# A change to a kernel

A Trainium2 kernel in raw Bass. Each change is traced through the code before it is run; then its result is given, and at the end why.

## The inputs

The reference program's inputs, by name, type and shape:

~~~text
x: float32 [16, 128, 160]
ctx_2048: float32 [16, 128, 256]
fside_S_0: float32 [128]
L0_xattn_W_q: float32 [160, 160]
L0_xattn_W_k: float32 [256, 160]
L0_xattn_W_v: float32 [256, 160]
L0_xattn_W_k_ip: float32 [256, 160]
L0_xattn_W_v_ip: float32 [256, 160]
L0_xattn_W_out: float32 [160, 160]
L0_xattn_b_out: float32 [160]
~~~

## The kernel

This version passes the check below. Parts that the changes do not touch are left out, as marked.

~~~python
from contextlib import ExitStack
import concourse.bass as bass
from concourse import mybir
F32 = mybir.dt.float32
F32R = mybir.dt.float32r
ALU = mybir.AluOpType
ACT = mybir.ActivationFunctionType
AX_X = mybir.AxisListType.X
B, S, C = 16, 128, 160
H, D = 20, 8
T, NIP, E = 124, 4, 256
TOK = T + NIP
EC = E // 128
CH = C // 2
CR = CH + 1
WIN = NIP + TOK
ROWS = 4 * D
HG = 4
G = H // HG
# ... lines 20 to 22 left out
TAIL = 3
LAST = B - TAIL
# ... lines 25 to 30 left out
def xattn_program(nc, xT, xn, ctxT, ipT, ipn, smask, wq, wk, wv, wkip, wvip, wout, ident, hmask, k_d, q_d, vip_d, out):
    with ExitStack() as ctx:
# ... lines 33 to 38 left out
        wq_sb = sb("wq_sb", [CH, 2, C])
        wq_scaled = sb("wq_scaled", [CH, 2, C])
        wk_sb = sb("wk_sb", [128, EC, C])
        wv_sb = sb("wv_sb", [128, EC, C])
        wkip_sb = sb("wkip_sb", [128, EC, C])
        wvip_sb = sb("wvip_sb", [128, EC, C])
        wout_sb = sb("wout_sb", [CR, 2, C])
        ident_sb = sb("ident_sb", [128, 128])
        smask_sb = sb("smask_sb", [S, 1])
        hmask_sb = sb("hmask_sb", [CH, 2, H])
        vipT_sb = sb("vipT_sb", [CH, 2, TAIL, NIP])
        vspread = sb("vspread", [CH, TAIL, 2, H * NIP])
        vw_sb = sb("vw_sb", [CH, TAIL, C])
        tailT = [sb(f"tailT{k}", [CR, 3, S]) for k in range(TAIL)]
# ... lines 53 to 66 left out
        ipT_sb = sb("ipT_sb", [128, EC, B * NIP])
# ... lines 68 to 71 left out
        ipunitT = sb("ipunitT", [128, EC, B * NIP])
        kip_split = sb("kip_split", [CH, 2, 2, B * NIP], F32R)
        vip_sb = sb("vip_sb", [B * NIP, C])
        xT_sb = two(sb, "xT_sb", [CH, 2, S])
        xn_sb = two(sb, "xn_sb", [S, C])
        ctxT_sb = two(sb, "ctxT_sb", [128, EC, WIN])
        g_stage = sb("g_stage", [TOK, WIN])
        v_stage = sb("v_stage", [T, C])
        kq_split = sb("kq_split", [CH, 4, 2, TOK], F32R)
        q_stack = two(sb, "q_stack", [128, G, S], F32R)
        k_diag = two(sb, "k_diag", [128, G, HG, TOK], F32R)
        main_rhs = two(sb, "main_rhs", [TOK, NPAIR, RW])
# ... lines 84 to 113 left out
        out_sb = two(sb, "out_sb", [S, C])
# ... lines 115 to 118 left out
        main_ps = two(bank, "main_ps")
        pa = bank("pa")
        pb = bank("pb")
# ... lines 122 to 128 left out
        s_wvip_in = sem("s_wvip_in")
        s_const_in = sem("s_const_in")
        s_vip_out = sem("s_vip_out")
        s_ctx_in = two(sem, "s_ctx_in")
        s_xT_in = two(sem, "s_xT_in")
        s_xn_in = two(sem, "s_xn_in")
        s_vrep_in = two(sem, "s_vrep_in")
        s_kst = sem("s_kst")
        s_qst = sem("s_qst")
# ... lines 138 to 140 left out
        s_store = two(sem, "s_store")
        s_hmask_in = sem("s_hmask_in")
        s_wout_in = sem("s_wout_in")
        s_tail_xn_in = sem("s_tail_xn_in")
        s_tail_store = sem("s_tail_store")
        s_vipT_mm = sem("s_vipT_mm")
        s_vipT = sem("s_vipT")
        s_vspread = sem("s_vspread")
        s_vw_mm = sem("s_vw_mm")
        s_vw = sem("s_vw")
        s_tail_tr = sem("s_tail_tr")
        s_tail_T = sem("s_tail_T")
        s_tail_mm = sem("s_tail_mm")
# ... lines 154 to 166 left out
        s_ipunitT = sem("s_ipunitT")
# ... lines 168 to 173 left out
        s_kq_mm = sem("s_kq_mm")
        s_gv_mm = sem("s_gv_mm")
        s_scores = sem("s_scores")
# ... lines 177 to 182 left out
        s_hi = sem("s_hi")
        s_exp = sem("s_exp")
        s_probsT = sem("s_probsT")
        s_ipexp = sem("s_ipexp")
        s_lo = sem("s_lo")
        s_kcol = sem("s_kcol")
# ... lines 189 to 195 left out
        s_final = sem("s_final")
        s_ipcol = sem("s_ipcol")
# ... lines 198 to 215 left out
        def has(w, lag=0, ahead=0):
            return w is None or 0 <= w - lag + ahead < B
        def has_group(w, g, lag):
            return w is None or 0 <= G * w + g - lag < G * B
        def wait(eng, s, value):
            if isinstance(value, int) and value <= 0:
                return
            eng.wait_ge(s, value)
        def ip_output(eng, b, p, i):
# ... lines 225 to 228 left out
            eng.tensor_tensor(ip_prod[:, :, :, :], vrep[n][:, :, :, :],
                               ip_probs[:, :, :].rearrange("s h m -> s m h").unsqueeze(3).broadcast_to([S, NIP, H, D]),
                               ALU.mult).then_inc(s_ipout, 1)
            r = ip_prod[:, :, :, :].rearrange("s m h d -> s m (h d)")
            wait(eng, s_ipout, 3 * (b - 3) + 1)
            eng.tensor_tensor(ip_half[:, :, :], r[:, 0:2, :], r[:, 2:4, :], ALU.add).then_inc(s_ipout, 1)
            wait(eng, s_ipout, 3 * (b - 3) + 2)
            wait(eng, s_attn, b - 3)
            eng.tensor_tensor(ip_out[:, :], ip_half[:, 0, :], ip_half[:, 1, :], ALU.add).then_inc(s_ipout, 1)
        def store_k(eng, n):
            for x in range(2):
                src = kq_split[:, x, :, :].rearrange("p a t -> p (a t)").bitcast(F32)
                eng.dma_start(k_d[n, x * CH:(x + 1) * CH, :, :],
                              src.unsqueeze(1).broadcast_to([CH, 2, 2 * TOK])).then_inc(s_kst, 16)
        def store_q(eng, n):
            for x in range(2):
                for a in range(2):
                    eng.dma_start(q_d[n, x * CH:(x + 1) * CH, :, a * S:(a + 1) * S],
                                  kq_split[:, 2 + x, :, :].bitcast(F32)).then_inc(s_qst, 16)
        def stacked_rows(dram, n, j, rows):
            return bass.AP(dram.tensor, dram.offset + n * G * HG * ROWS * TOK + j * ROWS * TOK,
                           [[TOK, rows], [HG * ROWS * TOK, G], [1, TOK]])
        def load_k(sp, n):
            for j in range(HG):
                sp.dma_start(k_diag[n][ROWS * j:ROWS * (j + 1), :, j, :].bitcast(F32),
                             stacked_rows(k_d, n, j, ROWS)).then_inc(s_kd[n], 16)
        def load_q(sp, n):
            sp.dma_start(q_stack[n][:, :, :].bitcast(F32), stacked_rows(q_d, n, 0, HG * ROWS)).then_inc(s_qd[n], 16)
        @block.sync
        def _(sp):
            sp.dma_start(ctxT_sb[0][:, :, NIP:TOK], ctxT[0]).then_inc(s_ctx_in[0], 16)
            sp.dma_start(ipT_sb[:, :, :], ipT).then_inc(s_ipT_in, 16)
            sp.dma_start(wkip_sb[:, :, :], wkip).then_inc(s_wkip_in, 16)
            sp.dma_start(xT_sb[0][:, :, :], xT[0]).then_inc(s_xT_in[0], 16)
# ... lines 263 to 265 left out
            sp.wait_ge(s_kcol, 1)
            store_k(sp, 0)
            sp.dma_start(ctxT_sb[1][:, :, NIP:TOK], ctxT[1]).then_inc(s_ctx_in[1], 16)
            sp.dma_start(xT_sb[1][:, :, :], xT[1]).then_inc(s_xT_in[1], 16)
            sp.wait_ge(s_zeros[0], 1)
            sp.wait_ge(s_kst, 32)
            load_k(sp, 0)
            sp.wait_ge(s_gstage, 1)
            sp.dma_start(main_rhs[0][:, :, D + 1:D + 1 + WIN],
                         g_stage[:, :].unsqueeze(1).broadcast_to([TOK, NPAIR, WIN])).then_inc(s_grep[0], 16)
# ... lines 276 to 299 stand in the diff
                    wait(sp, s_final, b - 3)
                    sp.dma_start(xn_sb[p][:, :], xn[b - 2]).then_inc(s_xn_in[p], 16)
                    if w is None or w - 2 < LAST:
                        wait(sp, s_ipout, 3 * (b - 4) + 1)
                        sp.dma_start(vrep[p][:, :, :, :].rearrange("s m h d -> s (m h d)"),
# ... lines 305 to 314 stand in the diff
            windows(sp, window)
            sp.dma_start(tail_xn[:, :], xn[B - 1]).then_inc(s_tail_xn_in, 16)
            sp.wait_ge(s_final, LAST)
            sp.dma_start(xn_sb[0][:, :], xn[B - 2]).then_inc(s_xn_in[0], 16)
            sp.wait_ge(s_final, LAST + 1)
            sp.dma_start(out[LAST], out_sb[1][:, :]).then_inc(s_store[1], 16)
            sp.wait_ge(s_final, LAST + 2)
            sp.dma_start(out[LAST + 1], out_sb[0][:, :]).then_inc(s_store[0], 16)
            sp.wait_ge(s_final, LAST + 3)
            sp.dma_start(out[LAST + 2], tail_out[:, :]).then_inc(s_tail_store, 16)
            sp.wait_ge(s_store[0], 16 * (B // 2))
            sp.wait_ge(s_store[1], 16 * (B // 2 - 1))
            sp.wait_ge(s_tail_store, 16)
        @block.gpsimd
        def _(pool):
# ... lines 330 to 333 left out
            for n in range(2):
                pool.memset(bass.AP(main_rhs[n], D, [[NPAIR * RW, TOK], [RW, NPAIR], [RW - 2 * D - 1, 2]]), 1.0)
            for k in range(TAIL):
                pool.memset(tailT[k][:, :, :], 1.0)
            pool.memset(oT[:, :, :], 1.0).then_inc(s_fill, 1)
            def ip_columns(b, p):
                cols = bass.AP(ctxT_sb[p], 0, [[EC * WIN, 128], [WIN, EC], [TOK, 2], [1, NIP]])
                src = ipunitT[:, :, bass.ds(b * NIP, NIP)].unsqueeze(2).broadcast_to([128, EC, 2, NIP])
                pool.tensor_copy(cols, src).then_inc(s_ipcol, 1)
            def k_columns(b):
                pool.tensor_copy(kq_split[:, 0:2, :, T:TOK].bitcast(F32),
                                 kip_split[:, :, :, bass.ds(b * NIP, NIP)].bitcast(F32)).then_inc(s_kcol, 1)
# ... lines 346 to 349 left out
            pool.wait_ge(s_lo, 1)
            k_columns(0)
            pool.wait_ge(s_ipunitT, 1)
            for b in range(2):
                ip_columns(b, b)
            def v_columns(n, vst, mains):
                wait(pool, s_vstage, vst)
                wait(pool, s_main, mains)
                r = main_rhs[n]
                vs = v_stage[:, :].rearrange("t (r a d) -> t r a d", a=2, d=D)
                ones = one[0:T, 0:1].unsqueeze(2).broadcast_to([T, NPAIR, D])
# ... lines 361 to 379 stand in the diff
                                       per_head(rnorm, NIP), ALU.mult).then_inc(s_fuse, 1)
                    wait(pool, s_fuse, 2 * (b - 2) + 1)
                    wait(pool, s_ipstage, b - 1)
                    pool.tensor_tensor(fused[:, :, :], fused[:, :, :], ip_stage[:, :, :], ALU.add).then_inc(s_fuse, 1)
                if has(w, lag=3):
                    ip_output(pool, b, p, i)
                if has(w, lag=2):
                    wait(pool, s_attn, b - 3)
                    pool.tensor_tensor(text[p][:, :].rearrange("s (r a d) -> s r a d", a=2, d=D), v_sum,
                                       per_head(rden, D), ALU.mult).then_inc(s_text, 1)
                if has(w, lag=1):
                    wait(pool, s_max, G * b)
# ... lines 392 to 403 stand in the diff
                                       ipmax[:, :].unsqueeze(2).broadcast_to([S, H, NIP]), ALU.subtract).then_inc(s_centred, 1)
                if has(w, lag=2):
                    wait(pool, s_ipexp, b - 1)
                    pool.tensor_tensor(ip_exp_half[:, :, :], ip_exp[:, :, 0:2], ip_exp[:, :, 2:4], ALU.add).then_inc(s_ipsum, 1)
                    wait(pool, s_ipsum, 2 * (b - 2) + 1)
# ... lines 409 to 414 stand in the diff
                    wait(pool, s_rip, b - 1)
                    pool.tensor_tensor(rip_masked[:, :], rip[:, :], smask_sb[:, 0:1].broadcast_to([S, H]),
                                       ALU.mult).then_inc(s_ipprobs, 1)
                    wait(pool, s_ipprobs, 2 * (b - 2) + 1)
                    wait(pool, s_ipout, 3 * (b - 3) + 1)
                    pool.tensor_tensor(ip_probs[:, :, :], ip_exp[:, :, :],
                                       rip_masked[:, :].unsqueeze(2).broadcast_to([S, H, NIP]), ALU.mult).then_inc(s_ipprobs, 1)
# ... lines 422 to 427 stand in the diff
            pool.tensor_tensor(fused[:, :, :].rearrange("s (r a) m -> s r a m", a=2), num,
                               per_head(rnorm, NIP), ALU.mult).then_inc(s_fuse, 1)
            pool.wait_ge(s_fuse, 2 * (B - 2) + 1)
            pool.wait_ge(s_ipstage, B - 1)
            pool.tensor_tensor(fused[:, :, :], fused[:, :, :], ip_stage[:, :, :], ALU.add).then_inc(s_fuse, 1)
# ... lines 433 to 437 left out
        def _(act):
# ... lines 439 to 441 left out
            act.activation(wq_scaled[:, :, :], wq_sb[:, :, :], ACT.Copy, scale=SCALE).then_inc(s_wq, 1)
            act.wait_ge(s_kq_mm, 1)
            act.activation(kq_split[:, 0:2, 0, 0:T], pb[0:CH, 0:2 * TOK].rearrange("p (x t) -> p x t", t=TOK)[:, :, 0:T],
                           ACT.Copy).then_inc(s_hi, 1)
            act.wait_ge(s_kip_mm, 1)
            act.activation(kip_split[:, :, 0, :], probsT_ps[0][0:CH, 0:2 * B * NIP].rearrange("p (x t) -> p x t", x=2),
                           ACT.Copy).then_inc(s_kiphi, 1)
            act.wait_ge(s_kq_mm, 2)
            act.activation(kq_split[:, 2:4, 0, :], score_ps[1][0:CH, 0:2 * S].rearrange("p (x t) -> p x t", x=2),
                           ACT.Copy).then_inc(s_hi, 1)
            def gv_stage():
                act.activation(g_stage[0:T, :], pa[0:T, 0:WIN], ACT.Copy).then_inc(s_gstage, 1)
            def v_stages():
                act.activation(v_stage[:, :], pa[0:T, WIN:WIN + C], ACT.Copy).then_inc(s_vstage, 1)
            act.wait_ge(s_lo, 2)
            store_q(act, 0)
            act.wait_ge(s_fill, 2)
            act.wait_ge(s_gv_mm, 1)
            gv_stage()
            v_stages()
            act.wait_ge(s_qst, 64)
# ... lines 463 to 468 stand in the diff
                act.activation(probsT[tp][:, :, :].rearrange("t h s -> t (h s)"), probsT_ps[tp][0:T, :],
                               ACT.Copy).then_inc(s_probsT, 1)
            def window(b, p, i, w):
                n = 1 - p
# ... lines 473 to 487 stand in the diff
                        gv_stage()
                        wait(act, s_vcopy, b + 1)
                        v_stages()
                    if has_group(w, g, 2):
                        transposed(grp - 2, (p * G + g) % 2)
                    if g == 2 and has(w, lag=2):
# ... lines 494 to 496 left out
                    if has(w):
                        act.wait_ge(s_max, grp + 1)
                        for j in range(HG):
                            h = HG * g + j
                            last = act.activation(probs[p][:, h, :], score_ps[(p * G + g) % 2][:, j * TOK:j * TOK + T],
# ... lines 502 to 504 left out
            def turned(k, lo, hi, bank):
                act.activation(tailT[k][0:CH, lo:hi, :], bank[0:CH, lo * S:hi * S].rearrange("c (a s) -> c a s", s=S),
                               ACT.Copy).then_inc(s_tail_T, 1)
            transposed(B * G - 2, 0)
            act.wait_ge(s_tail_tr, 1)
            turned(0, 0, 3, pa)
            transposed(B * G - 1, 1)
            for k in range(2):
# ... lines 513 to 518 stand in the diff
                    turned(2, 0, 2, score_ps[1])
                act.wait_ge(s_tail_tr, 4 + k)
                turned(1 + k, 2, 3, score_ps[k])
        @block.vector
        def _(dve):
            dve.memset(k_diag[0][:, :, :, :].bitcast(F32), 0.0).then_inc(s_zeros[0], 1)
            dve.wait_ge(s_ipn_in, 16)
            dve.tensor_tensor_reduce(ip_junk[:, :], ip_sb[:, :], ip_sb[:, :], 1.0, 0.0, ALU.mult, ALU.add,
# ... lines 527 to 529 left out
            dve.wait_ge(s_hi, 1)
            dve.tensor_tensor(kq_split[:, 0:2, 1, 0:T], pb[0:CH, 0:2 * TOK].rearrange("p (x t) -> p x t", t=TOK)[:, :, 0:T],
                              kq_split[:, 0:2, 0, 0:T], ALU.subtract).then_inc(s_lo, 1)
            dve.wait_ge(s_kiphi, 1)
            dve.tensor_tensor(kip_split[:, :, 1, :], probsT_ps[0][0:CH, 0:2 * B * NIP].rearrange("p (x t) -> p x t", x=2),
                              kip_split[:, :, 0, :], ALU.subtract).then_inc(s_kip, 1)
            dve.wait_ge(s_iprn, 1)
            dve.tensor_scalar(ipunit[:, :], ip_sb[:, :], ip_ss[:, 2:3], 0.5, ALU.mult, ALU.mult).then_inc(s_ipunit, 1)
            dve.wait_ge(s_hi, 2)
            dve.tensor_tensor(kq_split[:, 2:4, 1, :], score_ps[1][0:CH, 0:2 * S].rearrange("p (x t) -> p x t", x=2),
                              kq_split[:, 2:4, 0, :], ALU.subtract).then_inc(s_lo, 1)
# ... lines 541 to 549 stand in the diff
                least, denom, kept = tiles
                def paired(t):
                    return t[:, heads].rearrange("s (r a) -> s r a", a=2)
                den = bass.AP(small[n], NIP + PG * g0 * SMALL, [[NPAIR * SMALL, S], [SMALL, PG * (g1 - g0)], [2 * D + 1, 2]])
                dve.scalar_tensor_tensor(out=paired(least), in0=den, scalar=EPS2, in1=den, op0=ALU.mult,
                                         op1=ALU.mult).then_inc(count, 1)
# ... lines 556 to 561 stand in the diff
                if gg == 0:
                    wait(dve, s_text, b - 1)
                for r in range(PG):
                    pair = (b * G + g - 4) * PG + r
                    wait(dve, s_norm, pair - 1)
                    wait(dve, s_main, pair + 1)
                    for a in range(2):
                        h = HG * gg + 2 * r + a
                        u = main_ps[r][:, a * (T + SMALL):a * (T + SMALL) + T]
                        dve.tensor_tensor_reduce(junk[:, 2 * r + a, :], u, probs[wb][:, h, :], 1.0, 0.0, ALU.mult,
                                                 ALU.add, norm2[wb][:, h:h + 1])
                    dve.tensor_copy(small[wb][:, PG * gg + r, :], main_ps[r][:, T:T + SMALL]).then_inc(s_norm, 1)
            def window(b, p, i, w):
                n = 1 - p
                for g in range(G):
                    grp = b * G + g
                    if g == 3 and has(w, lag=3):
# ... lines 579 to 581 left out
                        dve.tensor_tensor(attn_out[:, :], ip_out[:, :], text[n][:, :], ALU.add).then_inc(s_attn, 1)
                    if g == 4 and has(w, lag=2):
# ... lines 584 to 586 left out
                    if g == 4 and has(w, lag=1):
                        wait(dve, s_norm, NPAIR * b)
                        wait(dve, s_text, b - 1)
                        wait(dve, s_rnorm, b - 1)
                        stats(b, n, 0, G, (guard, rden, clamped), s_stats, 3 * (b - 1))
                    if g == 4 and has(w, lag=3):
                        wait(dve, s_final_mm, b - 2)
# ... lines 594 to 603 stand in the diff
                        wait(dve, s_fuse, 2 * (b - 1))
                        dve.tensor_reduce(ipmax[:, :], fused[:, :, :], AX_X, ALU.max).then_inc(s_ipmax, 1)
                    if g == 3 and has(w, lag=3):
                        wait(dve, s_oT_tr, b - 2)
                        wait(dve, s_final_mm, b - 3)
                        dve.tensor_copy(oT[0:CH, :, :].rearrange("c a s -> c (a s)"), pa[0:CH, 0:2 * S]).then_inc(s_oT, 1)
                    if has(w):
                        wait(dve, s_scores, grp + 1)
                        if g == 0:
                            wait(dve, s_ipstage, b - 1)
                        sc = score_ps[(p * G + g) % 2][:, :].rearrange("s (h t) -> s h t", t=TOK)
                        dve.tensor_copy(ip_score[p][:, HG * g:HG * g + HG, :], sc[:, :, T:TOK])
                        dve.tensor_reduce(negmax[p][:, HG * g:HG * g + HG], sc[:, :, 0:T], AX_X, ALU.max,
                                          negate=True).then_inc(s_max, 1)
# ... lines 618 to 623 stand in the diff
                v_sum = bass.AP(small[n], NIP + 1, [[NPAIR * SMALL, S], [SMALL, NPAIR], [D, 2], [1, D]])
                per = denom[:, :].rearrange("s (r a) -> s r a", a=2).unsqueeze(3).broadcast_to([S, NPAIR, 2, D])
                dve.tensor_tensor(dst[:, :].rearrange("s (r a d) -> s r a d", a=2, d=D), v_sum, per,
                                  ALU.mult).then_inc(s_tail_text, 1)
            def over_image_tokens(k):
                dve.wait_ge(s_tail_exp, k + 1)
                dve.tensor_reduce(tail_sum[:, :], tail_exp[k][:, :, :], AX_X, ALU.add).then_inc(s_tail_chain, 1)
                dve.wait_ge(s_tail_chain, 2 * k + 1)
                dve.reciprocal(tail_rip[:, :], tail_sum[:, :]).then_inc(s_tail_chain, 1)
                dve.wait_ge(s_tail_chain, 2 * k + 2)
                dve.scalar_tensor_tensor(out=tail_probs[k][:, :, :], in0=tail_exp[k][:, :, :], scalar=smask_sb[:, 0:1],
                                         in1=tail_rip[:, :].unsqueeze(2).broadcast_to([S, H, NIP]), op0=ALU.mult,
                                         op1=ALU.mult).then_inc(s_tail_probs, 1)
# ... lines 637 to 644 left out
            dve.tensor_tensor(tail_centred[0][:, :, :], fused[:, :, :],
                              ipmax[:, :].unsqueeze(2).broadcast_to([S, H, NIP]), ALU.subtract).then_inc(s_tail_centred, 1)
            norms(B, 0, 3)
            dve.wait_ge(s_norm, NPAIR * B)
            stats(B, 1, PARTED, G, tiles, s_tail_stats, 3)
            dve.wait_ge(s_attn, LAST)
            text_out(0, text[0], rden)
            dve.wait_ge(s_tail_stats, 6)
# ... lines 653 to 662 stand in the diff
            dve.tensor_tensor(tail_fused[:, :, :].rearrange("s (r a) m -> s r a m", a=2), num, per,
                              ALU.mult).then_inc(s_fuse, 1)
            dve.wait_ge(s_fuse, 2 * (B - 1) + 1)
            dve.tensor_tensor(tail_fused[:, :, :], tail_fused[:, :, :], ip_score[1][:, :, :], ALU.add).then_inc(s_fuse, 1)
            dve.wait_ge(s_fuse, 2 * B)
            dve.tensor_reduce(tail_max[:, :], tail_fused[:, :, :], AX_X, ALU.max).then_inc(s_ipmax, 1)
# ... lines 669 to 679 stand in the diff
        @block.tensor
        def _(pe):
            def project_k(bank, n, width):
                for x in range(2):
                    for c in range(EC):
                        mm = pe.matmul(bank[0:CH, x * TOK:x * TOK + width], wk_sb[:, c, x * CH:(x + 1) * CH],
                                       ctxT_sb[n][:, c, NIP:NIP + width], start=(c == 0), stop=(c == EC - 1))
                return mm
            def project_q(bank, lo, n):
                for x in range(2):
                    for c in range(2):
                        mm = pe.matmul(bank[0:CH, lo + x * S:lo + (x + 1) * S], wq_scaled[:, c, x * CH:(x + 1) * CH],
                                       xT_sb[n][:, c, :], start=(c == 0), stop=(c == 1))
                return mm
            def gram_and_v(n):
                for lo, width, r in ((0, WIN, ctxT_sb[n]), (WIN, C, wv_sb)):
                    for c in range(EC):
                        mm = pe.matmul(pa[0:T, lo:lo + width], ctxT_sb[n][:, c, NIP:TOK], r[:, c, :],
                                       start=(c == 0), stop=(c == EC - 1))
                return mm
            pe.wait_ge(s_ctx_in[0], 16)
            pe.wait_ge(s_wk_in, 16)
            project_k(pb, 0, T).then_inc(s_kq_mm, 1)
            pe.wait_ge(s_ipT_in, 16)
            pe.wait_ge(s_wkip_in, 16)
            for x in range(2):
                for c in range(EC):
                    mm = pe.matmul(probsT_ps[0][0:CH, x * B * NIP:(x + 1) * B * NIP], wkip_sb[:, c, x * CH:(x + 1) * CH],
                                   ipT_sb[:, c, :], start=(c == 0), stop=(c == EC - 1))
            mm.then_inc(s_kip_mm, 1)
            pe.wait_ge(s_xT_in[0], 16)
            pe.wait_ge(s_wq, 1)
            project_q(score_ps[1], 0, 0).then_inc(s_kq_mm, 1)
            pe.wait_ge(s_ident_in, 16)
            pe.wait_ge(s_ipunit, 1)
            for c in range(EC):
                mm = pe.transpose(main_ps[1][:, c * B * NIP:(c + 1) * B * NIP], ipunit[:, c * 128:(c + 1) * 128],
                                  ident_sb[0:B * NIP, 0:B * NIP])
            mm.then_inc(s_ipunit_T, 1)
# ... lines 719 to 745 stand in the diff
                wait(pe, s_exp, (b * G + g) - 1)
                wait(pe, s_probsT, (b * G + g) - 3)
                for j in range(HG):
                    mm = pe.transpose(probsT_ps[tp][0:T, j * S:(j + 1) * S], probs[tb][:, HG * tg + j, :],
                                      ident_sb[:, :])
                mm.then_inc(s_transp, 1)
            def mains(b, p, i, g, w):
                mg, mb = (g - 3) % G, (p if g >= 3 else 1 - p)
                mp = (p * G + g - 3) % 2
                if mg == 0:
                    wait(pe, s_grep[mb], 16 * (i + 1))
# ... lines 757 to 763 stand in the diff
                    wait(pe, s_norm, pair - 1)
                    blk = main_rhs[mb][0:T, PG * mg + r, :]
                    pe.matmul(main_ps[r][:, 0:MAIN], probsT[mp][:, 2 * r, :], blk[:, RW - MAIN:RW],
                              start=True, stop=True)
                    pe.matmul(main_ps[r][:, MAIN:2 * MAIN], probsT[mp][:, 2 * r + 1, :], blk[:, 0:MAIN],
                              start=True, stop=True).then_inc(s_main, 1)
            def window(b, p, i, w):
                n = 1 - p
                for g in range(G):
                    grp = b * G + g
                    if g == 3 and has(w, lag=3):
                        wait(pe, s_attn, b - 2)
                        if has(w, ahead=1):
                            wait(pe, s_vstage, b + 2)
                        wait(pe, s_final, b - 3)
                        for c in range(2):
                            mm = pe.transpose(pa[0:CH, c * S:(c + 1) * S], attn_out[:, c * CH:(c + 1) * CH], ident_sb[:, :])
                        mm.then_inc(s_oT_tr, 1)
                    if has(w):
# ... lines 783 to 785 left out
                        wait(pe, s_exp, grp - 1)
                        pe.matmul(score_ps[(p * G + g) % 2][:, :], q_stack[p][:, g, :],
                                  k_diag[p][:, g, :, :].rearrange("r h t -> r (h t)"), start=True,
                                  stop=True).then_inc(s_scores, 1)
# ... lines 790 to 808 stand in the diff
                        wait(pe, s_lo, b + 3)
                        project_k(pb, p, TOK)
                        project_q(pb, 2 * TOK, p).then_inc(s_kq_mm, 1)
                    if g == 1 and has(w) and has(w, ahead=1):
                        wait(pe, s_final, b - 3)
                        wait(pe, s_vstage, b + 1)
                        gram_and_v(n).then_inc(s_gv_mm, 1)
            windows(pe, window)
            def turn_text(k, src, bank):
                for x in range(2):
                    mm = pe.transpose(bank[0:CH, x * S:(x + 1) * S], src[:, x * CH:(x + 1) * CH], ident_sb[:, :])
                return mm
            def turn_probs(src, bank):
                return pe.transpose(bank[0:H * NIP, 2 * S:3 * S], src[:, :, :].rearrange("s h m -> s (h m)"), ident_sb[:, :])
            def project_text(k, bank):
                for x in range(2):
                    pe.matmul(bank[:, 0:C], tailT[k][:, x, :], wout_sb[:, x, :], start=(x == 0), stop=False)
            def project_probs(k, bank):
                return pe.matmul(bank[:, 0:C], tailT[k][0:H * NIP, 2, :], vw_sb[:, k, :], start=False, stop=True)
            transposes(B, 0, 0)
            pe.wait_ge(s_text, LAST + 1)
            pe.wait_ge(s_ipprobs, 2 * (LAST + 1))
            pe.wait_ge(s_final, LAST)
            turn_text(0, text[1], pa)
            turn_probs(ip_probs, pa).then_inc(s_tail_tr, 1)
# ... lines 834 to 847 stand in the diff
            pe.wait_ge(s_probsT, B * G)
            project_text(1, probsT_ps[0])
            pe.wait_ge(s_tail_T, 3)
            project_text(2, probsT_ps[1])
            pe.wait_ge(s_tail_T, 4)
            project_probs(1, probsT_ps[0]).then_inc(s_tail_mm, 1)
            pe.wait_ge(s_tail_probs, 2)
            turn_probs(tail_probs[1], score_ps[1]).then_inc(s_tail_tr, 1)
            pe.wait_ge(s_tail_T, 5)
            project_probs(2, probsT_ps[1]).then_inc(s_tail_mm, 1)
def kernel(x, ctx_2048, fside_S_0, L0_xattn_W_q, L0_xattn_W_k, L0_xattn_W_v, L0_xattn_W_k_ip, L0_xattn_W_v_ip,
# ... lines 859 to 869 left out
    wout_rows = np.zeros((CH + 1, 2, C), np.float32)
    wout_rows[:CH] = chunks(wout, 2)
    wout_rows[CH, 1] = np.asarray(L0_xattn_b_out)
    ip = np.ascontiguousarray(cx[:, T:].reshape(B * NIP, E))
    arrays = {
        "xT": np.ascontiguousarray(x.reshape(B, S, 2, CH).transpose(0, 3, 2, 1)),
        "xn": np.ascontiguousarray(x),
        "ctxT": np.ascontiguousarray(cx[:, :T].reshape(B, T, EC, 128).transpose(0, 3, 2, 1)),
        "ipT": np.ascontiguousarray(ip.reshape(B * NIP, EC, 128).transpose(2, 1, 0)),
# ... lines 879 to 881 left out
        "wk": chunks(wk, EC),
        "wv": chunks(wv_swapped, EC),
        "wkip": chunks(wkip, EC),
        "wvip": chunks(wvip, EC),
        "wout": wout_rows,
        "ident": np.eye(128, dtype=np.float32),
        "hmask": np.ascontiguousarray(np.repeat(np.eye(H, dtype=np.float32), D, axis=0).reshape(2, CH, H).transpose(1, 0, 2)),
# ... lines 889 to 892 left out
    k_d = nc.dram_tensor("k_d", (2, C, 2, 2 * TOK), F32, kind="Internal").ap()
# ... lines 894 to 899 left out
~~~

## The check

Each version is built for the chip and then run in the instruction-level simulator with its race detector on. The run must end, and the outputs must be finite and agree with the reference within bounds. A version can fail by a data race, a semaphore race, a deadlock, NaN or inf, wrong values, a read of memory that it has not written, or a refusal by the build. The simulator fills memory that was never written with NaN and refuses most reads of bytes that still belong to an earlier tile.

## Change 1, to the kernel above

~~~diff
--- before.py
+++ after.py
@@ -276,24 +276,19 @@
             sp.dma_start(wvip_sb[:, :, :], wvip).then_inc(s_wvip_in, 16)
             sp.dma_start(smask_sb[:, :], smask).then_inc(s_const_in, 16)
             sp.wait_ge(s_zeros[1], 1)
+            sp.wait_ge(s_kcol, 2)
+            store_k(sp, 1)
+            store_q(sp, 1)
             def window(b, p, i, w):
                 n = 1 - p
                 if w == 1:
                     sp.wait_ge(s_vip, 1)
                     sp.dma_start(vip_d, vip_sb[:, :]).then_inc(s_vip_out, 16)
-                if has(w) and has(w, ahead=1):
-                    wait(sp, s_kcol, b + 2)
-                    store_k(sp, n)
-                    store_q(sp, n)
                 if has(w) and has(w, ahead=2):
                     wait(sp, s_gv_mm, b + 1)
                     sp.dma_start(ctxT_sb[p][:, :, NIP:TOK], ctxT[b + 2]).then_inc(s_ctx_in[p], 16)
+                    wait(sp, s_scores, G * b)
                     sp.dma_start(xT_sb[p][:, :, :], xT[b + 2]).then_inc(s_xT_in[p], 16)
-                if has(w) and has(w, ahead=1):
-                    wait(sp, s_kst, 32 * (b + 2))
-                    load_k(sp, n)
-                    wait(sp, s_qst, 64 * (b + 2))
-                    load_q(sp, n)
                 if has(w, lag=2):
                     if w == 2:
                         sp.wait_ge(s_vip_out, 16)
@@ -305,10 +300,21 @@
                                      bass.AP(vip_d.tensor, vip_d.offset + (b - 2) * (NIP * C),
                                              [[0, S], [1, NIP * C]])).then_inc(s_vrep_in[p], 16)
                 if has(w) and has(w, ahead=1):
+                    if w == B - 2:
+                        wait(sp, s_scores, G * b)
+                    wait(sp, s_kst, 32 * (b + 2))
+                    load_k(sp, n)
+                    wait(sp, s_qst, 64 * (b + 2))
+                    load_q(sp, n)
+                if has(w) and has(w, ahead=1):
                     wait(sp, s_main, NPAIR * b)
                     wait(sp, s_gstage, b + 2)
                     sp.dma_start(main_rhs[n][:, :, D + 1:D + 1 + WIN],
                                  g_stage[:, :].unsqueeze(1).broadcast_to([TOK, NPAIR, WIN])).then_inc(s_grep[n], 16)
+                if has(w) and has(w, ahead=2):
+                    wait(sp, s_kcol, b + 3)
+                    store_k(sp, p)
+                    store_q(sp, p)
                 if has(w, lag=3):
                     wait(sp, s_final, b - 2)
                     sp.dma_start(out[b - 3], out_sb[n][:, :]).then_inc(s_store[n], 16)
@@ -361,19 +367,18 @@
                 pool.tensor_tensor(r[0:T, :, 0:D], vs[:, :, 0, :], ones, ALU.mult)
                 pool.tensor_tensor(r[0:T, :, RW - D:RW], vs[:, :, 1, :], ones, ALU.mult).then_inc(s_vcopy, 1)
             v_columns(0, 1, 0)
-            pool.wait_ge(s_hmask_in, 16)
-            pool.wait_ge(s_vipT, 1)
-            for k in range(TAIL):
-                pool.tensor_tensor(vspread[:, k, :, :].rearrange("p x (h m) -> p x h m", m=NIP),
-                                   vipT_sb[:, :, k, :].unsqueeze(2).broadcast_to([CH, 2, H, NIP]),
-                                   hmask_sb[:, :, :].unsqueeze(3).broadcast_to([CH, 2, H, NIP]),
-                                   ALU.mult).then_inc(s_vspread, 1)
             def per_head(t, width):
                 return t[:, :].rearrange("s (r a) -> s r a", a=2).unsqueeze(3).broadcast_to([S, NPAIR, 2, width])
             def window(b, p, i, w):
                 n = 1 - p
                 num = bass.AP(small[p], 0, [[NPAIR * SMALL, S], [SMALL, NPAIR], [SMALL - NIP, 2], [1, NIP]])
                 v_sum = bass.AP(small[p], NIP + 1, [[NPAIR * SMALL, S], [SMALL, NPAIR], [D, 2], [1, D]])
+                if w == 0:
+                    pool.wait_ge(s_lo, 3)
+                    k_columns(1)
+                if has(w) and has(w, ahead=2):
+                    wait(pool, s_gv_mm, b + 1)
+                    ip_columns(b + 2, p)
                 if has(w, lag=2):
                     wait(pool, s_rnorm, b - 1)
                     pool.tensor_tensor(fused[:, :, :].rearrange("s (r a) m -> s r a m", a=2), num,
@@ -392,12 +397,6 @@
                     wait(pool, s_fuse, 2 * (b - 1))
                     pool.tensor_tensor(ip_stage[:, :, :], ip_score[n][:, :, :],
                                        one[:, 0:1].unsqueeze(2).broadcast_to([S, H, NIP]), ALU.mult).then_inc(s_ipstage, 1)
-                if has(w) and has(w, ahead=1):
-                    wait(pool, s_lo, b + 3)
-                    k_columns(b + 1)
-                if has(w) and has(w, ahead=2):
-                    wait(pool, s_gv_mm, b + 1)
-                    ip_columns(b + 2, p)
                 if has(w, lag=2):
                     wait(pool, s_ipmax, b - 1)
                     pool.tensor_tensor(centred[:, :, :], fused[:, :, :],
@@ -409,6 +408,9 @@
                     pool.tensor_tensor(ipsum[:, :], ip_exp_half[:, :, 0], ip_exp_half[:, :, 1], ALU.add).then_inc(s_ipsum, 1)
                 if has(w, ahead=1):
                     v_columns(n, b + 2, NPAIR * b)
+                if has(w) and has(w, ahead=2):
+                    wait(pool, s_lo, b + 4)
+                    k_columns(b + 2)
                 if has(w, lag=2):
                     if w == 2:
                         pool.wait_ge(s_const_in, 16)
@@ -422,6 +424,14 @@
                 if has(w, lag=1):
                     wait(pool, s_stats, 3 * b)
                     pool.tensor_tensor(rnorm[:, :], clamped[:, :], exponent[:, :], ALU.pow).then_inc(s_rnorm, 1)
+                if w == 1:
+                    pool.wait_ge(s_hmask_in, 16)
+                    pool.wait_ge(s_vipT, 1)
+                    for k in range(TAIL):
+                        pool.tensor_tensor(vspread[:, k, :, :].rearrange("p x (h m) -> p x h m", m=NIP),
+                                           vipT_sb[:, :, k, :].unsqueeze(2).broadcast_to([CH, 2, H, NIP]),
+                                           hmask_sb[:, :, :].unsqueeze(3).broadcast_to([CH, 2, H, NIP]),
+                                           ALU.mult).then_inc(s_vspread, 1)
             windows(pool, window)
             pool.wait_ge(s_rnorm, B - 1)
             num = bass.AP(small[0], 0, [[NPAIR * SMALL, S], [SMALL, NPAIR], [SMALL - NIP, 2], [1, NIP]])
@@ -463,6 +473,12 @@
             load_q(act, 0)
             act.dma_start(wout_sb[:, :, :], wout).then_inc(s_wout_in, 16)
             act.dma_start(hmask_sb[:, :, :], hmask).then_inc(s_hmask_in, 16)
+            def high_part(b):
+                wait(act, s_kq_mm, b + 2)
+                wait(act, s_kst, 32 * b)
+                wait(act, s_qst, 64 * b)
+                act.activation(kq_split[:, :, 0, :], pb[0:CH, :].rearrange("p (x t) -> p x t", x=4),
+                               ACT.Copy).then_inc(s_hi, 1)
             def transposed(t, tp):
                 wait(act, s_transp, t + 1)
                 wait(act, s_main, PG * t - PG)
@@ -473,15 +489,9 @@
                 for g in range(G):
                     grp = b * G + g
                     if g == 1 and w == 0:
-                        act.wait_ge(s_vw_mm, 1)
-                        act.activation(vw_sb[:, :, :].rearrange("p k c -> p (k c)"), main_ps[1][0:CH, 0:TAIL * C],
-                                       ACT.Copy).then_inc(s_vw, 1)
-                    if g == 0 and has(w) and has(w, ahead=1):
-                        wait(act, s_kq_mm, b + 3)
-                        wait(act, s_kst, 32 * (b + 1))
-                        wait(act, s_qst, 64 * (b + 1))
-                        act.activation(kq_split[:, :, 0, :], pb[0:CH, :].rearrange("p (x t) -> p x t", x=4),
-                                       ACT.Copy).then_inc(s_hi, 1)
+                        high_part(1)
+                    if g == 3 and has(w) and has(w, ahead=2):
+                        high_part(b + 2)
                     if g == 2 and has(w) and has(w, ahead=1):
                         wait(act, s_gv_mm, b + 2)
                         wait(act, s_grep[p], 16 * (i + 1))
@@ -513,6 +523,9 @@
                 act.wait_ge(s_tail_centred, k + 1)
                 act.activation(tail_exp[k][:, :, :], tail_centred[k][:, :, :], ACT.Exp).then_inc(s_tail_exp, 1)
                 if k == 0:
+                    act.wait_ge(s_vw_mm, 1)
+                    act.activation(vw_sb[:, :, :].rearrange("p k c -> p (k c)"), pb[0:CH, 0:TAIL * C],
+                                   ACT.Copy).then_inc(s_vw, 1)
                     act.wait_ge(s_tail_tr, 2)
                     turned(1, 0, 2, score_ps[0])
                     act.wait_ge(s_tail_tr, 3)
@@ -541,9 +554,6 @@
             dve.wait_ge(s_ipunit_T, 1)
             dve.tensor_copy(ipunitT[:, :, :].rearrange("p c t -> p (c t)"),
                             main_ps[1][:, 0:EC * B * NIP]).then_inc(s_ipunitT, 1)
-            dve.wait_ge(s_vipT_mm, 1)
-            dve.tensor_copy(vipT_sb[:, :, :, :].rearrange("p x k m -> p (x k m)"),
-                            main_ps[0][0:CH, 0:2 * TAIL * NIP]).then_inc(s_vipT, 1)
             dve.wait_ge(s_fill, 2)
             def stats(b, n, g0, g1, tiles, count, before):
                 heads = slice(HG * g0, HG * g1)
@@ -556,6 +566,10 @@
                 dve.reciprocal(paired(denom), den).then_inc(count, 1)
                 wait(dve, count, before + 1)
                 dve.tensor_tensor(kept[:, heads], norm2[n][:, heads], least[:, heads], ALU.max).then_inc(count, 1)
+            def low_part(b):
+                wait(dve, s_hi, b + 2)
+                dve.tensor_tensor(kq_split[:, :, 1, :], pb[0:CH, :].rearrange("p (x t) -> p x t", x=4),
+                                  kq_split[:, :, 0, :], ALU.subtract).then_inc(s_lo, 1)
             def norms(b, p, g):
                 wb = p if g >= 4 else 1 - p
                 gg = (g - 4) % G
@@ -594,10 +608,10 @@
                         wait(dve, s_xn_in[n], 16 * (i - 1 + p))
                         wait(dve, s_store[n], 16 * (i - 2 + p))
                         dve.tensor_tensor(out_sb[n][:, :], pa[:, 0:C], xn_sb[n][:, :], ALU.add).then_inc(s_final, 1)
-                    if g == 0 and has(w) and has(w, ahead=1):
-                        wait(dve, s_hi, b + 3)
-                        dve.tensor_tensor(kq_split[:, :, 1, :], pb[0:CH, :].rearrange("p (x t) -> p x t", x=4),
-                                          kq_split[:, :, 0, :], ALU.subtract).then_inc(s_lo, 1)
+                    if g == 1 and w == 0:
+                        low_part(1)
+                    if g == 3 and has(w) and has(w, ahead=2):
+                        low_part(b + 2)
                     if has_group(w, g, 4):
                         norms(b, p, g)
                     if g == 1 and has(w, lag=2):
@@ -618,6 +632,9 @@
                     if g == 2 and w == 0:
                         dve.wait_ge(s_ipv_mm, 1)
                         dve.tensor_copy(vip_sb[:, :], main_ps[0][0:B * NIP, 0:C]).then_inc(s_vip, 1)
+                        dve.wait_ge(s_vipT_mm, 1)
+                        dve.tensor_copy(vipT_sb[:, :, :, :].rearrange("p x k m -> p (x k m)"),
+                                        main_ps[1][0:CH, 0:2 * TAIL * NIP]).then_inc(s_vipT, 1)
             windows(dve, window)
             tiles = (tail_guard, tail_rden, tail_clamped)
             def text_out(n, dst, denom):
@@ -653,10 +670,6 @@
             text_out(1, tail_text, tail_rden)
             dve.wait_ge(s_const_in, 16)
             over_image_tokens(0)
-            dve.wait_ge(s_tail_mm, 1)
-            dve.wait_ge(s_xn_in[1], 16 * (B // 2 - 1))
-            dve.wait_ge(s_store[1], 16 * (B // 2 - 2))
-            dve.tensor_tensor(out_sb[1][:, :], pb[:, 0:C], xn_sb[1][:, :], ALU.add).then_inc(s_final, 1)
             num = bass.AP(small[1], 0, [[NPAIR * SMALL, S], [SMALL, NPAIR], [SMALL - NIP, 2], [1, NIP]])
             per = tail_rnorm[:, :].rearrange("s (r a) -> s r a", a=2).unsqueeze(3).broadcast_to([S, NPAIR, 2, NIP])
             dve.wait_ge(s_tail_rnorm, 2)
@@ -669,11 +682,15 @@
             dve.wait_ge(s_ipmax, B)
             dve.tensor_tensor(tail_centred[1][:, :, :], tail_fused[:, :, :],
                               tail_max[:, :].unsqueeze(2).broadcast_to([S, H, NIP]), ALU.subtract).then_inc(s_tail_centred, 1)
+            dve.wait_ge(s_tail_mm, 1)
+            dve.wait_ge(s_xn_in[1], 16 * (B // 2 - 1))
+            dve.wait_ge(s_store[1], 16 * (B // 2 - 2))
+            dve.tensor_tensor(out_sb[1][:, :], pa[:, 0:C], xn_sb[1][:, :], ALU.add).then_inc(s_final, 1)
+            over_image_tokens(1)
             dve.wait_ge(s_tail_mm, 2)
             dve.wait_ge(s_xn_in[0], 16 * (B // 2))
             dve.wait_ge(s_store[0], 16 * (B // 2 - 1))
             dve.tensor_tensor(out_sb[0][:, :], probsT_ps[0][:, 0:C], xn_sb[0][:, :], ALU.add).then_inc(s_final, 1)
-            over_image_tokens(1)
             dve.wait_ge(s_tail_mm, 3)
             dve.wait_ge(s_tail_xn_in, 16)
             dve.tensor_tensor(tail_out[:, :], probsT_ps[1][:, 0:C], tail_xn[:, :], ALU.add).then_inc(s_final, 1)
@@ -719,27 +736,7 @@
             pe.wait_ge(s_wv_in, 16)
             pe.wait_ge(s_ipcol, 1)
             gram_and_v(0).then_inc(s_gv_mm, 1)
-            pe.wait_ge(s_wvip_in, 16)
-            for x in range(2):
-                for c in range(EC):
-                    mm = pe.matmul(main_ps[0][0:CH, x * TAIL * NIP:(x + 1) * TAIL * NIP], wvip_sb[:, c, x * CH:(x + 1) * CH],
-                                   ipT_sb[:, c, LAST * NIP:B * NIP], start=(c == 0), stop=(c == EC - 1))
-            mm.then_inc(s_vipT_mm, 1)
-            pe.wait_ge(s_ctx_in[1], 16)
-            pe.wait_ge(s_xT_in[1], 16)
-            pe.wait_ge(s_ipcol, 2)
-            pe.wait_ge(s_lo, 2)
-            project_k(pb, 1, TOK)
-            project_q(pb, 2 * TOK, 1).then_inc(s_kq_mm, 1)
             pe.wait_ge(s_fill, 2)
-            pe.wait_ge(s_wout_in, 16)
-            pe.wait_ge(s_ipunitT, 1)
-            for k in range(TAIL):
-                pe.wait_ge(s_vspread, k + 1)
-                for x in range(2):
-                    mm = pe.matmul(main_ps[1][0:CH, k * C:(k + 1) * C], vspread[:, k, x, :], wout_sb[0:CH, x, :],
-                                   start=(x == 0), stop=(x == 1))
-            mm.then_inc(s_vw_mm, 1)
             def transposes(b, p, g):
                 tg, tb = (g - 2) % G, (p if g >= 2 else 1 - p)
                 tp = (p * G + g) % 2
@@ -757,7 +754,7 @@
                     wait(pe, s_vcopy, b + 1)
                     if w == 0:
                         pe.wait_ge(s_vip, 1)
-                    pe.wait_ge(s_vw, 1)
+                    pe.wait_ge(s_vipT, 1)
                 wait(pe, s_probsT, b * G + g - 2)
                 for r in range(PG):
                     pair = (b * G + g) * PG + r - 3 * PG
@@ -790,19 +787,33 @@
                     if has_group(w, g, 2):
                         transposes(b, p, g)
                     if g == 3 and has(w, lag=3):
+                        if w == 3:
+                            pe.wait_ge(s_wout_in, 16)
                         wait(pe, s_oT, b - 2)
                         for c in range(2):
                             mm = pe.matmul(pa[:, 0:C], oT[:, c, :], wout_sb[:, c, :], start=(c == 0), stop=(c == 1))
                         mm.then_inc(s_final_mm, 1)
+                    if w == 0 and g == 0:
+                        pe.wait_ge(s_ctx_in[1], 16)
+                        pe.wait_ge(s_xT_in[1], 16)
+                        pe.wait_ge(s_ipcol, 2)
+                        project_k(pb, 1, TOK)
+                        project_q(pb, 2 * TOK, 1).then_inc(s_kq_mm, 1)
                     if w == 0 and g == 1:
-                        pe.wait_ge(s_vipT, 1)
+                        pe.wait_ge(s_wvip_in, 16)
+                        for x in range(2):
+                            for c in range(EC):
+                                mm = pe.matmul(main_ps[1][0:CH, x * TAIL * NIP:(x + 1) * TAIL * NIP],
+                                               wvip_sb[:, c, x * CH:(x + 1) * CH], ipT_sb[:, c, LAST * NIP:B * NIP],
+                                               start=(c == 0), stop=(c == EC - 1))
+                        mm.then_inc(s_vipT_mm, 1)
                         for c in range(EC):
                             mm = pe.matmul(main_ps[0][0:B * NIP, 0:C], ipT_sb[:, c, :], wvip_sb[:, c, :],
                                            start=(c == 0), stop=(c == EC - 1))
                         mm.then_inc(s_ipv_mm, 1)
                     if has_group(w, g, 3):
                         mains(b, p, i, g, w)
-                    if g == 4 and has(w) and has(w, ahead=2):
+                    if g == 2 and has(w) and has(w, ahead=2):
                         wait(pe, s_ctx_in[p], 16 * (i + 2))
                         wait(pe, s_xT_in[p], 16 * (i + 2))
                         wait(pe, s_ipcol, b + 3)
@@ -834,14 +845,22 @@
             mains(B, 0, B // 2, 0, B)
             transposes(B, 0, 1)
             mains(B, 0, B // 2, 1, B)
-            pe.wait_ge(s_tail_T, 1)
-            project_text(0, pb)
-            project_probs(0, pb).then_inc(s_tail_mm, 1)
             mains(B, 0, B // 2, 2, B)
+            pe.wait_ge(s_wout_in, 16)
+            for k in range(TAIL):
+                pe.wait_ge(s_vspread, k + 1)
+                for x in range(2):
+                    mm = pe.matmul(pb[0:CH, k * C:(k + 1) * C], vspread[:, k, x, :], wout_sb[0:CH, x, :],
+                                   start=(x == 0), stop=(x == 1))
+            mm.then_inc(s_vw_mm, 1)
             pe.wait_ge(s_tail_text, 1)
             turn_text(1, text[0], score_ps[0]).then_inc(s_tail_tr, 1)
             pe.wait_ge(s_tail_text, 2)
             turn_text(2, tail_text, score_ps[1]).then_inc(s_tail_tr, 1)
+            pe.wait_ge(s_tail_T, 1)
+            project_text(0, pa)
+            pe.wait_ge(s_vw, 1)
+            project_probs(0, pa).then_inc(s_tail_mm, 1)
             pe.wait_ge(s_tail_T, 2)
             pe.wait_ge(s_tail_probs, 1)
             turn_probs(tail_probs[0], score_ps[0]).then_inc(s_tail_tr, 1)
~~~

### Trace

1. The hunks, in order.
   - sync prologue: `store_k(sp, 1)` and `store_q(sp, 1)` after `s_kcol` 2.
   - sync window: stores for batch b+2 at the end; `load_k`/`load_q` later; new waits on `s_scores` at `G * b`.
   - gpsimd: `vspread` moves to w == 1, `k_columns(1)` to w == 0, `ip_columns` to the window head, and `k_columns(b + 2)` after `v_columns`.
   - scalar: `high_part(1)` at w 0 g 1, `high_part(b + 2)` at g 3; the `vw_sb` copy moves to the tail and reads `pb`.
   - vector: `low_part` likewise; the `vipT_sb` copy reads `main_ps[1]` at w 0 g 2; the `out_sb[1]` sum reads `pa`, after the second centring; `over_image_tokens(1)` is earlier.
   - tensor: batch 1 projects in w 0 g 0, batch b+2 at g 2; the vipT matmuls go to w 0 g 1 in `main_ps[1]`; the wout wait goes to w == 3; vw goes to `pb` and text 0 to `pa` in the tail.

2. Counts of the split. Batch 0 gives `s_kq_mm`, `s_hi` and `s_lo` 2 each, so batch m ends at m+2. `high_part(m)` waits `s_kq_mm` m+2 and `low_part(m)` waits `s_hi` m+2. `k_columns(b + 2)` waits `s_lo` b+4, and gives `s_kcol` b+3, which sync awaits. For b = 0: 4, 4, 4, 3. For b = 13: 17, 17, 17, 16. All agree.

3. Can `kq_split` be overwritten under a store? `high_part(m)` waits `s_kst` 32m and `s_qst` 64m: exactly all stores of batches 0 to m-1 (two and four DMAs each). Batch m's stores are issued only after `s_kcol` m+1, which follows that high part, so no later DMA fills the counts. The Trainium skill says a DMA has landed only at its full increment; these are full totals. Closed.

4. `pb` reuse. Window b writes batch b+2 after `wait(pe, s_lo, b + 3)`, the low part of b+1. For batch 1 the explicit `pe.wait_ge(s_lo, 2)` is gone. Does anything still order `pb` and `score_ps[1]`? The projection stands behind the g 0 score matmul. That matmul needs `k_diag[0]` and `q_stack[0]`; `load_k(0)` follows `s_kst` 32 and `s_kcol` 1, thus `s_lo` 1; `load_q(act, 0)` follows `s_lo` 2. The waits on those loads are in the left-out lines 783-785, which the diff leaves alone. The chain covers both banks.

5. `k_diag` and `q_stack`. The projection used to follow the last score at g 4; now it is at g 2, and the high and low parts are at g 3 of window b-1, ahead of vector's wait for score 3, so `s_kcol` for batch b+1 no longer proves scores 3 and 4 of window b-1 complete. Does `load_k(sp, n)` then overwrite a live read? Windows up to 13 run `wait(sp, s_scores, G * b)` before the xT load, earlier on the same queue; window 14 has `if w == B - 2: wait(sp, s_scores, G * b)`. At b = 1 that is 5 scores, at b = 14 it is 70: every score of batch b-1. If w is None, `has(w, ahead=2)` is true, so the first wait stands. Closed.

6. DRAM slots. `store_k(sp, p)` of b+2 overwrites `k_d[p]`, read by `load_k` of batch b. `s_kcol` b+3 follows the g 2 projection of window b, itself behind the g 0 score that consumed those loads. The q slot follows the same chain. `load_k` of b+1 waits `s_kst` 32(b+2), stored at the end of window b-1 (in the prologue for b = 0).

7. Inputs. `xT_sb[p]` and `ctxT_sb[p]` take b+2 after `s_gv_mm` b+1, at window b-1 g 1, later than batch b's projection at window b-2 g 2. For p = 0, i = 0 PE waits 32 on each, the second load. `ip_columns(b + 2, p)` waits the same `s_gv_mm` and writes columns 0:4 and 128:132, apart from the DMA's 4:128; PE awaits `s_ipcol` b+3.

8. Start cycle? Sync blocks on `s_kcol` 2, from pool at w 0 after `s_lo` 3, from vector g 1, from scalar `high_part(1)`, from PE w 0 g 0. PE there needs `ctxT[1]` and `xT[1]`, issued earlier by sync, and `s_ipcol` 2, from the pool prologue. Vector and scalar need only group 0 first. PE g 1 needs `wvip`, issued before sync's block. PE g 2 needs sync's window 0 and `s_lo` 3. No cycle.

9. Middle trip, b = 4. Before that, PE g 2 projects batch 6 with `s_lo` 7 (window 3 g 3) and its two loads, the xT one after `s_scores` 20. Before it `mains` g 2 needs norms up to vector g 2, which precede `low_part(6)`. Scalar passes `gv_stage` at g 2, then `high_part(6)` at g 3 needs `s_kst` 192, stored at the end of window 3. Pool reaches `k_columns(6)` after `v_columns`, which needs `s_vstage` 6 (scalar g 2) and mains through PE g 2. Sync's earlier wait for `s_gstage` 6 is scalar g 2. In w 14, no stores remain. No engine waits for its own later work.

10. `main_ps` at start. `ipunitT` was read from `main_ps[1]`; the direct PE wait is gone, but `s_ipcol` 1 and 2 come from pool after `s_ipunitT` 1. vipT takes 24 columns of bank 1, vip 160 of bank 0. Vector copies both at g 2, and `mains` at g 3 waits `s_vip` and `s_vipT`. Pool's `vspread` at w 1 waits `s_vipT` and `s_hmask_in`.

11. Does `if w == 3` guard the first read of `wout_sb`? The body of `windows` is left out. The printed tests with lag 3 need w 0, 1, 2 to be known, and p with i pairs the windows, so a loop in pairs would begin at 4 at the earliest even value after 2. The line then exists at the first final matmul. This rests partly on an unseen body.

12. Tail, PE: the vw matmuls write 480 fp32 columns of `pb`, within 512. Each k group completes before the next start; the Trainium skill says start clears bits, not data, so finished groups keep values. Batch 15's `pb` readers finished before its scores through `s_lo`, `s_kcol` and the loads. Pool filled `vspread` at w 1, with waits 1 to 3.

13. `pa` in the tail: `turned(0, 0, 3, pa)` gives `s_tail_T` 1; PE waits it before `project_text(0, pa)`, then `s_vw` before the probs part. Vector reads `pa` after `s_tail_mm` 1. No later write to `pa` is printed.

14. Tail cycle? Scalar does exp 0, vw copy, turned twice, then `s_tail_tr` 4. PE gives `s_vw_mm`, tr 2 and 3, awaits T 1 and `s_vw`, gives mm 1, then needs T 2 and `s_tail_probs` 1 for tr 4. Vector gives probs 1 and centred 2 before awaiting mm 1. `over_image_tokens(1)` needs exp 1, which follows T 4, which follows tr 4, which does not need vector's later work. mm 2 needs T 4 only; then probs 2, tr 5, T 5, mm 3. `s_final` still rises in the order `out_sb[1]`, `out_sb[0]`, `tail_out`, as sync expects.

15. New operands: scalar and vector read `pb` and `pa`, vector also `main_ps[1]`, pool touches SBUF only, outputs to PSUM are matmuls in fp32. Legal.

16. No fault is found. The riskiest access is the load into `k_diag[n]` while scores 3 and 4 of the previous window may run, closed by `wait(sp, s_scores, G * b)`. The residual doubt is the unseen `windows` body behind `w == 3` and the unseen load waits. The forecast is a pass.

Verdict before the run: it passes the check (chance of passing: 84 in 100).

### Result

The version passed the check. It also gave the right result on a Trainium2 chip.

## Why change 1 passed

A near version failed with a data race:

~~~text
RaceCondition: Single-core race (core 0)
WRITE(k_diag0) without proper synchronization with prior op READ(k_diag0) which is PE instruction #52, but this WRITE is only synchronized with PE instructions through #51. The current op is SDMA packets on HWDGE queue of SP (qSPDynamicHW) engines 0,1,2,3,4,5,6,7,8,9,10,11,12,13,14,15 (#41 on engine 0).
Prior Instruction I-2233 :  PE Matmult wait:S[s_exp]>=2 out=[dt.float32@score_ps1_set:[[512, 128], [1, 512]]] in=[dt.float32r@k_diag0_set+1536:[[2560, 128], [1, 512]], dt.float32r@q_stack0_set+384:[[640, 128], [1, 128]]] start_tensor_calc=True stop_tensor_calc=True tile_size=(128, 128) tile_position=(0, 0)  update:S[s_scores]++1
[cut]
~~~

From that version to this one:

~~~diff
--- before.py
+++ after.py
@@ -288,4 +288,5 @@
                     wait(sp, s_gv_mm, b + 1)
                     sp.dma_start(ctxT_sb[p][:, :, NIP:TOK], ctxT[b + 2]).then_inc(s_ctx_in[p], 16)
+                    wait(sp, s_scores, G * b)
                     sp.dma_start(xT_sb[p][:, :, :], xT[b + 2]).then_inc(s_xT_in[p], 16)
                 if has(w, lag=2):
@@ -300,4 +301,6 @@
                                              [[0, S], [1, NIP * C]])).then_inc(s_vrep_in[p], 16)
                 if has(w) and has(w, ahead=1):
+                    if w == B - 2:
+                        wait(sp, s_scores, G * b)
                     wait(sp, s_kst, 32 * (b + 2))
                     load_k(sp, n)
~~~

The change moves the projection of batch b+2 from g 4 to g 2. It also moves the high and low parts to g 3 of window b-1, ahead of vector's wait for score 3, so a full `s_kcol` chain for batch b+1 no longer proves that scores 3 and 4 of window b-1 are done. `load_k(sp, n)` overwrites the `k_diag[n]` those scores read. `wait(sp, s_scores, G * b)`, earlier on the same queue, closes this: 5 increments at b = 1, every score of batch 0.

The near version lacks both waits on `s_scores`. Its message names a read at `k_diag0_set+1536` and `q_stack0_set+384`. One g takes 4 × 128 = 512 columns of `k_diag` and 128 of `q_stack`, so both give g = 3. `wait:S[s_exp]>=2` is `grp - 1`, so grp = 3: batch 0, score 3. The racing write is on the SP queue and ordered only through PE #51. It is likely `load_k(sp, 0)` in window 1, though the message does not name the loop.

Window 14 skips the block that holds the first wait, since `has(w, ahead=2)` is false. There `if w == B - 2:` supplies the wait with 70, all scores of batches 0 to 13. No run of a version with only one of the two waits is shown.

The deciding rule comes from the message and the code: the write must be ordered after every PE read of that buffer, not only after the projection that feeds the new data.

The trace in hindsight. The forecast was right. Step 5 decided it: it named scores 3 and 4 of window b-1 as the exposed reads and closed them with both waits, 5 at b = 1 and 70 at b = 14. The near run's read is score 3 of batch 0, as that step describes. Step 4 rested on the left-out load waits before the score matmul, and step 11 partly guessed at the body of `windows`. The pass settles both doubts for this version: no race on `pb` or `score_ps[1]` was reported, and the values were right with the `w == 3` guard on `wout_sb`.

To carry over. When a projection is moved ahead of the last reads of a double-buffered operand, check whether the reload was ordered after those reads only through the old position, and check the replacement wait also in the last windows where its enclosing condition is false.
